# Stage A rebalanced across engines: layer normalisation moved from the Vector to the Scalar engine, rotary sum moved to GpSimd

A Trainium2 kernel in raw Bass, reviewed for correctness before it was run.

## The reference

~~~python
import numpy as np
import jax
import jax.numpy as jnp
def _softmax(x, axis=-1):
    return jax.nn.softmax(x, axis=axis)
def _gelu(x):
    return jax.nn.gelu(x, approximate=True)
def _silu(x):
    return jax.nn.silu(x)
def _sigmoid(x):
    return jax.nn.sigmoid(x)
def _layernorm(x, axis=-1, eps=1e-05):
    m = jnp.mean(x, axis=axis, keepdims=True)
    v = jnp.var(x, axis=axis, keepdims=True)
    return (x - m) / jnp.sqrt(v + eps)
def _scatter_add(tgt, idx, src, axis=0):
    return tgt.at[idx].add(src)
def _segment_sum(src, seg, n):
    return jax.ops.segment_sum(src, seg, n)
kernel_name = 'mk_prb_d1_jaxref_r4_92c536'
def setup_inputs(seed: int=0):
    np.random.seed(seed)
    _w = jnp.asarray
    def _L0_attn_setup():
        import jax, jax.numpy as jnp
        import numpy as np
        EMBED_DIM = 256
        NUM_HEADS = 16
        HEAD_DIM = EMBED_DIM // NUM_HEADS
        ROPE_BASE = 10000.0
        def rotate_half(x):
            d = x.shape[-1] // 2
            x1, x2 = (x[..., :d], x[..., d:])
            return jnp.concatenate((-x2, x1), axis=-1)
        key = jax.random.key(seed)
        k_x, k_wqkv, k_bqkv, k_wo, k_bo = jax.random.split(key, 5)
        C = EMBED_DIM
        x = jax.random.normal(k_x, (4, 512, C), dtype=jnp.float32)
        s = 1.0 / np.sqrt(C)
        W_qkv = jax.random.uniform(k_wqkv, (C, 3 * C), minval=-s, maxval=s, dtype=jnp.float32)
        b_qkv = jax.random.uniform(k_bqkv, (3 * C,), minval=-s, maxval=s, dtype=jnp.float32)
        W_out = jax.random.uniform(k_wo, (C, C), minval=-s, maxval=s, dtype=jnp.float32)
        b_out = jax.random.uniform(k_bo, (C,), minval=-s, maxval=s, dtype=jnp.float32)
        return {'x': x, 'W_qkv': W_qkv, 'b_qkv': b_qkv, 'W_out': W_out, 'b_out': b_out}
    _L0_attn_in = _L0_attn_setup()
    def _L0_ffn_setup():
        import jax, jax.numpy as jnp
        import numpy as np
        B, S, H = (2, 256, 256)
        E, F = (16, 128)
        G, TOPK_G, TOPK = (4, 2, 4)
        N_SHARED = 2
        ROUTE_SCALE = 1.0
        FS = N_SHARED * F
        def _gate(x, w_gate):
            T = x.shape[0]
            scores = jax.nn.sigmoid(x @ w_gate.T)
            sv = scores.reshape(T, G, E // G)
            group_scores = jax.lax.top_k(sv, 2)[0].sum(-1)
            top_groups = jax.lax.top_k(group_scores, TOPK_G)[1]
            allowed = jnp.zeros((T, G), dtype=bool).at[jnp.arange(T)[:, None], top_groups].set(True)
            masked = jnp.where(allowed[:, :, None], sv, -jnp.inf).reshape(T, E)
            _, idx = jax.lax.top_k(masked, TOPK)
            w = jnp.take_along_axis(scores, idx, axis=1)
            w = w / (w.sum(-1, keepdims=True) + 1e-06) * ROUTE_SCALE
            return (w, idx)
        def _swiglu(x, w1, w3, w2):
            return jax.nn.silu(x @ w1.T) * (x @ w3.T) @ w2.T
        key = jax.random.key(seed)
        ks = jax.random.split(key, 8)
        scale = 0.02
        return {'hidden_states': jax.random.normal(ks[0], (B, S, H), dtype=jnp.float32), 'w_gate': jax.random.normal(ks[1], (E, H), dtype=jnp.float32) * scale, 'w1_e': jax.random.normal(ks[2], (E, F, H), dtype=jnp.float32) * scale, 'w3_e': jax.random.normal(ks[3], (E, F, H), dtype=jnp.float32) * scale, 'w2_e': jax.random.normal(ks[4], (E, H, F), dtype=jnp.float32) * scale, 'w1_s': jax.random.normal(ks[5], (FS, H), dtype=jnp.float32) * scale, 'w3_s': jax.random.normal(ks[6], (FS, H), dtype=jnp.float32) * scale, 'w2_s': jax.random.normal(ks[7], (H, FS), dtype=jnp.float32) * scale}
    _L0_ffn_in = _L0_ffn_setup()
    _d = {'L0_attn_x': _L0_attn_in['x'], 'L0_attn_W_qkv': _L0_attn_in['W_qkv'], 'L0_attn_b_qkv': _L0_attn_in['b_qkv'], 'L0_attn_W_out': _L0_attn_in['W_out'], 'L0_attn_b_out': _L0_attn_in['b_out'], 'L0_ffn_w_gate': _L0_ffn_in['w_gate'], 'L0_ffn_w1_e': _L0_ffn_in['w1_e'], 'L0_ffn_w3_e': _L0_ffn_in['w3_e'], 'L0_ffn_w2_e': _L0_ffn_in['w2_e'], 'L0_ffn_w1_s': _L0_ffn_in['w1_s'], 'L0_ffn_w3_s': _L0_ffn_in['w3_s'], 'L0_ffn_w2_s': _L0_ffn_in['w2_s']}
    _x0 = _d['L0_attn_x']
    _d['L0_attn_x'] = jax.random.normal(jax.random.fold_in(jax.random.key(seed), 1), (4, 1024, 256), dtype=_x0.dtype)
    del _x0
    return _d
def reference(L0_attn_x, L0_attn_W_qkv, L0_attn_b_qkv, L0_attn_W_out, L0_attn_b_out, L0_ffn_w_gate, L0_ffn_w1_e, L0_ffn_w3_e, L0_ffn_w2_e, L0_ffn_w1_s, L0_ffn_w3_s, L0_ffn_w2_s):
    def _L0_attn_ref(x, W_qkv, b_qkv, W_out, b_out):
        import jax, jax.numpy as jnp
        import numpy as np
        EMBED_DIM = 256
        NUM_HEADS = 16
        HEAD_DIM = EMBED_DIM // NUM_HEADS
        ROPE_BASE = 10000.0
        def rotate_half(x):
            d = x.shape[-1] // 2
            x1, x2 = (x[..., :d], x[..., d:])
            return jnp.concatenate((-x2, x1), axis=-1)
        B, T, C = x.shape
        H, Dh = (NUM_HEADS, HEAD_DIM)
        qkv = (x @ W_qkv + b_qkv).reshape(B, T, 3, H, Dh).transpose(2, 0, 3, 1, 4)
        q, k, v = (qkv[0], qkv[1], qkv[2])
        inv_freq = 1.0 / ROPE_BASE ** (jnp.arange(0, Dh, 2, dtype=jnp.float32) / Dh)
        freqs = jnp.arange(T, dtype=jnp.float32)[:, None] * inv_freq[None, :]
        emb = jnp.concatenate((freqs, freqs), axis=-1)
        cos, sin = (jnp.cos(emb), jnp.sin(emb))
        q = q * cos + rotate_half(q) * sin
        k = k * cos + rotate_half(k) * sin
        scale = 1.0 / np.sqrt(Dh)
        attn = jax.nn.softmax(jnp.einsum('bhqd,bhkd->bhqk', q, k) * scale, axis=-1)
        out = jnp.einsum('bhqk,bhkd->bhqd', attn, v)
        out = out.transpose(0, 2, 1, 3).reshape(B, T, C)
        return out @ W_out + b_out
    def _L0_ffn_ref(hidden_states, w_gate, w1_e, w3_e, w2_e, w1_s, w3_s, w2_s):
        import jax, jax.numpy as jnp
        import numpy as np
        B, S, H = (2, 256, 256)
        E, F = (16, 128)
        G, TOPK_G, TOPK = (4, 2, 4)
        N_SHARED = 2
        ROUTE_SCALE = 1.0
        FS = N_SHARED * F
        def _gate(x, w_gate):
            T = x.shape[0]
            scores = jax.nn.sigmoid(x @ w_gate.T)
            sv = scores.reshape(T, G, E // G)
            group_scores = jax.lax.top_k(sv, 2)[0].sum(-1)
            top_groups = jax.lax.top_k(group_scores, TOPK_G)[1]
            allowed = jnp.zeros((T, G), dtype=bool).at[jnp.arange(T)[:, None], top_groups].set(True)
            masked = jnp.where(allowed[:, :, None], sv, -jnp.inf).reshape(T, E)
            _, idx = jax.lax.top_k(masked, TOPK)
            w = jnp.take_along_axis(scores, idx, axis=1)
            w = w / (w.sum(-1, keepdims=True) + 1e-06) * ROUTE_SCALE
            return (w, idx)
        def _swiglu(x, w1, w3, w2):
            return jax.nn.silu(x @ w1.T) * (x @ w3.T) @ w2.T
        shape = hidden_states.shape
        x = hidden_states.reshape(-1, H)
        weights, idx = _gate(x, w_gate)
        combine = (jax.nn.one_hot(idx, E, dtype=x.dtype) * weights[..., None]).sum(1)
        g = jax.nn.silu(jnp.einsum('th,efh->tef', x, w1_e))
        u = jnp.einsum('th,efh->tef', x, w3_e)
        routed = jnp.einsum('tef,ehf,te->th', g * u, w2_e, combine)
        shared = _swiglu(x, w1_s, w3_s, w2_s)
        return (routed + shared).reshape(shape)
    x = L0_attn_x
    xn = _layernorm(x, axis=-1)
    x = x + _L0_attn_ref(xn, L0_attn_W_qkv, L0_attn_b_qkv, L0_attn_W_out, L0_attn_b_out) + _L0_ffn_ref(xn, L0_ffn_w_gate, L0_ffn_w1_e, L0_ffn_w3_e, L0_ffn_w2_e, L0_ffn_w1_s, L0_ffn_w3_s, L0_ffn_w2_s)
    return x
_drawn_inputs = setup_inputs
def setup_inputs(seed=0):
    import zlib
    import numpy as np
    out = dict(_drawn_inputs(seed))
    spreads = {}
    factors = {'L0_attn_W_qkv': 5.048,
     'L0_ffn_w_gate': 8.0,
     'L0_ffn_w1_e': 8.0,
     'L0_ffn_w3_e': 8.0,
     'L0_ffn_w2_e': 8.0,
     'L0_ffn_w1_s': 3.383,
     'L0_ffn_w3_s': 3.348,
     'L0_ffn_w2_s': 3.351,
     'L0_attn_b_qkv': 3.683,
     'L0_attn_b_out': 7.065}
    for name, (base, spread) in spreads.items():
        noise = np.random.default_rng([zlib.crc32(name.encode()), seed]).standard_normal(out[name].shape)
        drawn = base * np.exp(spread * noise) if base else spread * noise
        out[name] = jnp.asarray(drawn.astype(out[name].dtype))
    for name, factor in factors.items():
        out[name] = (out[name] * factor).astype(out[name].dtype)
    return out
~~~

## The kernel before

This version passed the check below.

Parts that the change does not touch are left out, as marked.

~~~python
from contextlib import ExitStack
import numpy as np
import concourse.bass as bass
from concourse import mybir
F32 = mybir.dt.float32
BF16 = mybir.dt.bfloat16
F32R = mybir.dt.float32r
I32, U32 = mybir.dt.int32, mybir.dt.uint32
ALU = mybir.AluOpType
ACT = mybir.ActivationFunctionType
AX = mybir.AxisListType
P = 128
B, T, C = 4, 1024, 256
N = B * T
H, D = 16, 16
NT = N // P
TPB = T // P
CC = C // P
E, F = 16, 128
NS = 2
G, TOPG, TOPK = 4, 2, 4
NX = N * TOPK // P + E
RW = C + 1
EPS = 1e-5
ROPE_BASE = 10000.0
HG = 4
NG = B * H // HG
GR = HG * D
QH = T // 2
VW = D + 1
PARTS = 2
Q_PART = [0, 0, 1]
K_PART = [0, 1, 0]
TERMS = len(Q_PART)
KR = TERMS * D
MR = PARTS
LANE = 64
SCALE = D ** -0.5
# ... lines 39 to 42 left out
def wait_alone(eng, sem, n, passed):
    eng.wait_ge(sem, n)
    eng.sem_inc(passed, 1)
class Chain:
    def __init__(self, eng, sem, passed=None):
# ... lines 48 to 56 left out
    def follow(self, passed):
        if passed is None:
            self.eng.wait_ge(self.sem, self.base + self.n)
        else:
            wait_alone(self.eng, self.sem, self.base + self.n, passed)
def rounds(eng, n, emit):
    emit(0)
    with eng.Fori(1, n) as j:
        emit(j)
def steps(eng, n, per, total, work):
    deepest = max(lag for lag, _ in work)
    def round_(j, count=per):
        for s in range(count):
            for lag, part in work:
                k = j * per + s - lag
                if isinstance(k, int) and not 0 <= k < total:
                    continue
                part(k, (s - lag) % per, j + (s - lag) // per)
# ... lines 75 to 78 left out
def stage_a(nc, x, w_qkvg, b_qkv, rope, s_q, s_k, s_v, s_xn, keep, first):
    W = 3 * C + E
    with ExitStack() as ctx:
        sb = lambda n, s, d=F32: ctx.enter_context(nc.sbuf_tensor(n, s, d))
        ps = lambda n, s: ctx.enter_context(nc.psum_tensor(n, s, F32))
        sem = lambda n: ctx.enter_context(nc.semaphore(n))
        xs = sb("xs", [P, NT, C])
        wsb = sb("wsb", [P, CC, W])
        brow = sb("brow", [1, W])
        brest = sb("brest", [1, W])
        bparts = [sb(f"bpart{n}", [1, W], BF16) for n in range(3)]
        bias3 = sb("bias3", [3, W], BF16)
        ones3 = sb("ones3", [3, P], BF16)
        ropesb = sb("ropesb", [P, TPB, 2, D])
        ident = keep["ident"]
        bnst = sb("bnst", [P, NT, 6])
        mv = sb("mv", [P, NT, 2])
        var = sb("var", [P, NT])
        std = sb("std", [P, NT])
        rstd = sb("rstd", [P, NT])
        nwt = sb("nwt", [P, NT])
        xn = sb("xn_a", [P, 4, C])
        xt = sb("xt_a", [P, 2, CC, P])
        qks = sb("qks", [P, 2, 2 * C])
        rc = sb("rc", [P, 2, 2 * C])
        rs = sb("rs", [P, 2, 2 * C])
        qr = sb("qr", [P, 2, 2 * C])
        stg = sb("stg", [P, 2, PARTS, 4, 4 * P], F32R)
        vst = sb("vst", [P, 2, H, VW])
        lg = sb("lg", [P, NT, E])
        gb = {n: sb("g_" + n, sh) for n, sh in dict(
            ex=[P, TPB, E], sc=[P, TPB, E], hi=[P, TPB * G, 2], lo=[P, TPB * G, 2], m1=[P, TPB * G],
            m2=[P, TPB * G], gs=[P, TPB, G], gt=[P, TPB, G, G], ge=[P, TPB, G, G], lt4=[P, G, G],
            rank=[P, TPB, G], ok=[P, TPB, G], ms=[P, TPB, E], top=[P, TPB, 8], a=[P, TPB, PAD + E], bq=[P, TPB, PAD + E],
            c=[P, TPB, PAD + E], ex2=[P, TPB, PAD + E], cnt=[P, TPB], ws=[P, TPB],
            kth=[P, TOPK], mw=[P, TPB, TOPK, E]).items()}
        pT = [ps(f"pT{i}", [P, 512]) for i in range(2)]
        pQ = [ps(f"pQ{i}", [P, 512]) for i in range(2)]
        pV = [ps(f"pV{i}", [P, 512]) for i in range(2)]
        pR = [ps(f"pR{i}", [P, 512]) for i in range(2)]
        x_in = [sem(f"x_in{b}") for b in range(B)]
        w_in, c_in, b_in, b3_in = sem("w_in"), sem("c_in"), sem("b_in"), sem("b3_in")
        id_ok, ones_ok, bp_ok = sem("id_ok"), sem("ones_ok"), sem("bp_ok")
        b0_ok, brest_ok, stats_ok = sem("b0_ok"), sem("brest_ok"), sem("stats_ok")
        dve_own, pool_own = sem("dve_own_a"), sem("pool_own_a")
        var_ok, std_ok = sem("var_ok"), sem("std_ok")
        xn_ok, xT_ok, xt_ok = sem("xn_ok"), sem("xT_ok"), sem("xt_ok")
        qk_ok, qks_ok, vg_ok, vs_ok = sem("qk_ok"), sem("qks_ok"), sem("vg_ok"), sem("vs_ok")
        rc_ok, rs_ok, qr_ok, qrT_ok = sem("rc_ok"), sem("rs_ok"), sem("qr_ok"), sem("qrT_ok")
        p1_ok, p2_ok = sem("p1_ok"), sem("p2_ok")
        st_out = [sem(f"st_out{i}") for i in range(2)]
        v_out = [sem(f"v_out{i}") for i in range(2)]
        xn_out = [sem(f"xn_out{i}") for i in range(4)]
        lg_ok, ex_ok, ex_used = sem("lg_ok"), sem("ex_ok"), sem("ex_used")
        sel_ok, mats_ok = sem("sel_ok"), sem("mats_ok")
        passed, passed_dve = sem("passed_a"), sem("passed_dve_a")
        block = ctx.enter_context(nc.Block())
        x_tiles = x.rearrange("b (n p) c -> b p n c", p=P)
        TURN, PROJ, ROT, BACK = 2, 3, 4, 6
        @block.sync
        def _(sp):
            sp.dma_start(brow[:, 0:3 * C], b_qkv.rearrange("(a c) -> a c", a=1)).then_inc(b_in, 16)
            sp.dma_start(xs[:, 0:TPB, :], x_tiles[0]).then_inc(x_in[0], 16)
            sp.dma_start(wsb[:], w_qkvg.rearrange("(c p) n -> p c n", p=P)).then_inc(w_in, 16)
            for b in range(1, B):
                sp.dma_start(xs[:, b * TPB:(b + 1) * TPB, :], x_tiles[b]).then_inc(x_in[b], 16)
            sp.dma_start(ropesb[:], rope.rearrange("(n p) a d -> p n a d", p=P)).then_inc(c_in, 16)
            sp.wait_ge(bp_ok, 3)
            for n in range(3):
                sp.dma_start(bias3[n:n + 1, :], bparts[n][:]).then_inc(b3_in, 16)
            def store_xn(k, t, b):
                sp.wait_ge(xn_ok, k + 1)
                sp.dma_start(s_xn[bass.ds(k * P, P), :], xn[:, t % 4, :]).then_inc(xn_out[t % 4], 16)
            def store_v(k, t, b):
                sp.wait_ge(vs_ok, k + 1)
                sp.dma_start(s_v[bass.ds(k * P, P), :, :], vst[:, t % 2, :, :]).then_inc(v_out[t % 2], 16)
            def store_parts(k, t, b):
                if isinstance(k, int) and k == NT - BACK + 1:
                    for i in range(2):
                        sp.wait_ge(st_out[i], STORES * 16 * (B - 1))
# ... lines 159 to 164 left out
                for part in range(PARTS):
                    for blk in range(4):
                        heads = slice((blk % 2) * H // 2, (blk % 2 + 1) * H // 2)
                        if blk < 2:
                            dst = s_q[hh, bass.ds(b, 1), part, :, heads, :]
                        else:
                            dst = s_k[bass.ds(b, 1), part, :, heads, hh * QH:(hh + 1) * QH]
                        sp.dma_start(dst.rearrange("b d h t -> (b h) d t"), stg[:, hh, part, blk, :].bitcast(F32))\
                            .then_inc(st_out[hh], 16)
            steps(sp, B, TPB, NT, [(0, store_xn), (PROJ, store_v), (BACK, store_parts)])
            for i in range(2):
                sp.wait_ge(v_out[i], 16 * NT // 2)
            load_values(sp, s_v, first["vt"], 0, 0, first["v_in"])
            for i in range(2):
                sp.wait_ge(st_out[i], STORES * 16 * B)
                sp.wait_ge(xn_out[2 * i], 16 * NT // 4)
                sp.wait_ge(xn_out[2 * i + 1], 16 * NT // 4)
        @block.gpsimd
        def _(pool):
            own = Chain(pool, pool_own)
            own.link(nc.gpsimd.memset(ident[:], 0.0))
            nc.gpsimd.affine_select(out=ident[:], in_=ident[:], compare_op=ALU.not_equal, fill=1.0, base=0,
                                    pattern=[[-1, P]], channel_multiplier=1).then_inc(id_ok, 1)
            nc.gpsimd.memset(ones3[:], 1.0).then_inc(ones_ok, 1)
            nc.gpsimd.memset(vst[:], 1.0).then_inc(ones_ok, 1)
            nc.gpsimd.memset(keep["ones"][:], 1.0).then_inc(mats_ok, 1)
            below = keep["below"]
            own.link(nc.gpsimd.memset(below[:], 1.0))
            nc.gpsimd.affine_select(out=below[:], in_=below[:], compare_op=ALU.is_gt, fill=0.0, base=0,
                                    pattern=[[1, P]], channel_multiplier=-1).then_inc(mats_ok, 1)
            pool.wait_ge(mats_ok, 2)
            for buf in range(2):
                for par in range(2):
                    rows = slice(par * LANE + LANE // 2, (par + 1) * LANE)
                    nc.gpsimd.memset(first["kt"][buf][rows, :, :].bitcast(F32), -1.0).then_inc(mats_ok, 1)
            pool.wait_ge(mats_ok, 6)
            pool.wait_ge(c_in, 16)
            def sines(k, t, b):
                sl = t % 2
                pool.wait_ge(qks_ok, k + 1)
                need(pool, qr_ok, k - 1)
                src = qks[:, sl, :].rearrange("p (h d) -> p h d", d=D)
                dst = rs[:, sl, :].rearrange("p (h d) -> p h d", d=D)
                sn = ropesb[:, t, 1:2, :]
                hd = D // 2
                nc.gpsimd.tensor_tensor(dst[:, :, 0:hd], src[:, :, hd:D],
                                        sn[:, :, 0:hd].to_broadcast([P, 2 * H, hd]), ALU.mult)
                nc.gpsimd.tensor_tensor(dst[:, :, hd:D], src[:, :, 0:hd],
                                        sn[:, :, hd:D].to_broadcast([P, 2 * H, hd]), ALU.mult).then_inc(rs_ok, 1)
                nc.gpsimd.tensor_tensor(rc[:, sl, :].rearrange("p (h d) -> p h d", d=D), src,
                                        ropesb[:, t, 0:1, :].to_broadcast([P, 2 * H, D]), ALU.mult).then_inc(rc_ok, 1)
            steps(pool, B, TPB, NT, [(PROJ, sines)])
        @block.vector
        def _(dve):
            own = Chain(dve, dve_own)
            v = nc.vector
            v.memset(brow[:, 3 * C:W], 0.0).then_inc(b0_ok, 1)
            dve.wait_ge(bp_ok, 1)
            dve.wait_ge(b_in, 16)
            dve.wait_ge(b0_ok, 1)
            v.tensor_tensor(brest[:], brow[:], bparts[0][:], ALU.subtract).then_inc(brest_ok, 1)
            dve.wait_ge(bp_ok, 2)
            dve.wait_ge(brest_ok, 1)
            v.tensor_tensor(bparts[2][:], brest[:], bparts[1][:], ALU.subtract).then_inc(bp_ok, 1)
            def spread(t0, t1):
                for t in range(t0, t1):
                    last = v.bn_aggr(mv[:, t, :], bnst[:, t, :])
                own.link(last)
                v.tensor_scalar(var[:, t0:t1], mv[:, t0:t1, 1], EPS, None, ALU.add).then_inc(var_ok, 1)
            def inverse_root(t0, t1, n):
                dve.wait_ge(std_ok, n)
                r_, w_, v_ = rstd[:, t0:t1], nwt[:, t0:t1], var[:, t0:t1]
                own.link(v.reciprocal(r_, std[:, t0:t1]))
                own.link(v.tensor_tensor(w_, r_, r_, ALU.mult))
                own.link(v.tensor_tensor(w_, w_, v_, ALU.mult))
                own.link(v.tensor_scalar(w_, w_, -0.5, 1.5, ALU.mult, ALU.add))
                own.link(v.tensor_tensor(r_, r_, w_, ALU.mult))
            dve.wait_ge(x_in[0], 16)
            for t in range(TPB):
                last = v.bn_stats(bnst[:, t, :], xs[:, t, :])
            own.link(last)
            spread(0, TPB)
            inverse_root(0, TPB, 1)
            own.link(v.memset(gb["lt4"][:], 0.0))
            for n in ("bq", "a", "c", "ex2"):
                own.link(v.memset(gb[n][:, :, 0:PAD], 0.0))
            for g in range(1, G):
                own.link(v.memset(gb["lt4"][:, g, 0:g], 1.0))
            for n in range(TOPK):
                own.link(v.memset(gb["kth"][:, n:n + 1], n + 1.0))
            dve.wait_ge(c_in, 16)
            setup = own.n
            def other_stats(k, t, b):
                if not isinstance(k, int):
                    return
                if t < 6:
                    for n in range(TPB + 4 * t, TPB + 4 * t + 4):
                        dve.wait_ge(x_in[n // TPB], 16)
                        last = v.bn_stats(bnst[:, n, :], xs[:, n, :])
                    if t == 5:
                        last.then_inc(stats_ok, 1)
                if t == 6:
                    dve.wait_ge(stats_ok, 1)
                    for n in range(TPB, NT):
                        last = v.bn_aggr(mv[:, n, :], bnst[:, n, :])
                    last.then_inc(stats_ok, 1)
                    dve.wait_ge(stats_ok, 2)
                    v.tensor_scalar(var[:, TPB:NT], mv[:, TPB:NT, 1], EPS, None, ALU.add).then_inc(var_ok, 1)
                if t == 7:
                    own.base, own.n = setup, 0
                    inverse_root(TPB, NT, 2)
            def normalise(k, t, b):
                need(dve, xT_ok, k - 3)
                need(dve, xn_out[t % 4], (b * TPB // 4 + t // 4) * 16)
                pick = lambda a: a.rearrange("p a b -> p (a b)")
                v.tensor_scalar(xn[:, t % 4, :], pick(xs[:, bass.ds(k, 1), :]),
                                pick(mv[:, bass.ds(k, 1), 0:1]), rstd[:, bass.ds(k, 1)],
                                ALU.subtract, ALU.mult).then_inc(xn_ok, 1)
            def rotate(k, t, b):
                dve.wait_ge(rc_ok, k + 1)
                dve.wait_ge(rs_ok, k + 1)
                need(dve, qrT_ok, k - 1)
                v.tensor_tensor(qr[:, t % 2, :], rc[:, t % 2, :], rs[:, t % 2, :], ALU.add).then_inc(qr_ok, 1)
            def rest(k, t, b):
                dve.wait_ge(p1_ok, k + 1)
                c0 = (t % 4) * P
                v.tensor_tensor(stg[:, t // 4, 1, :, c0:c0 + P], pR[t % 2][:, :].rearrange("p (k n) -> p k n", k=4),
                                stg[:, t // 4, 0, :, c0:c0 + P].bitcast(F32), ALU.subtract).then_inc(p2_ok, 1)
            def routing(k, t, b):
                if t == 3:
                    own.base, own.n = setup + ROOT_LINKS + b * ROUTE_LINKS, 0
                for piece in {3: (0, 1), 4: (2, 3), 5: (4, 5), 6: (6,), 7: (7,)}.get(t, ()):
                    route(nc, dve, own, gb, keep, b, piece, ex_ok, ex_used, sel_ok, passed_dve)
                assert t != TPB - 1 or own.n == ROUTE_LINKS, own.n
            steps(dve, B, TPB, NT, [(0, normalise), (0, other_stats), (BACK, rest), (ROT, rotate), (TPB, routing)])
            own.base, own.n = setup + ROOT_LINKS + B * ROUTE_LINKS, 0
            dve.wait_ge(sel_ok, B)
            own.link(v.tensor_reduce(keep["cntf"][:], keep["sel"][:].rearrange("p n e -> p e n"), AX.X, ALU.add))
            v.tensor_copy(keep["cnt"][:], keep["cntf"][:])
        @block.scalar
        def _(act):
            act.wait_ge(b_in, 16)
            act.wait_ge(b0_ok, 1)
            nc.scalar.activation(bparts[0][:], brow[:], ACT.Copy).then_inc(bp_ok, 1)
            act.wait_ge(brest_ok, 1)
            nc.scalar.activation(bparts[1][:], brest[:], ACT.Copy).then_inc(bp_ok, 1)
            act.wait_ge(ones_ok, 2)
            act.wait_ge(var_ok, 1)
            nc.scalar.activation(std[:, 0:TPB], var[:, 0:TPB], ACT.Sqrt).then_inc(std_ok, 1)
            def root(k, t, b):
                if isinstance(k, int) and t == 6:
                    act.wait_ge(var_ok, 2)
                    nc.scalar.activation(std[:, TPB:NT], var[:, TPB:NT], ACT.Sqrt).then_inc(std_ok, 1)
            def turn(k, t, b):
                act.wait_ge(xT_ok, k + 1)
                need(act, vg_ok, k - 1)
                nc.scalar.activation(xt[:, t % 2, :, :], pT[t % 2][:, 0:C].rearrange("p (c n) -> p c n", c=CC),
                                     ACT.Copy).then_inc(xt_ok, 1)
            def take(k, t, b):
                act.wait_ge(qk_ok, k + 1)
                need(act, qr_ok, k - 1)
                nc.scalar.activation(qks[:, t % 2, :], pQ[t % 2][:, :], ACT.Copy).then_inc(qks_ok, 1)
                act.wait_ge(vg_ok, k + 1)
                need(act, v_out[t % 2], (b * TPB // 2 + t // 2) * 16)
                nc.scalar.activation(vst[:, t % 2, :, 0:D],
                                     pV[t % 2][:, 0:C].rearrange("p (h d) -> p h d", d=D), ACT.Copy)\
                    .then_inc(vs_ok, 1)
                nc.scalar.activation(lg[:, bass.ds(k, 1), :], pV[t % 2][:, C:C + E].unsqueeze(1), ACT.Copy)\
                    .then_inc(lg_ok, 1)
                if t == TPB - 1:
                    act.wait_ge(lg_ok, k + 1)
                    need(act, ex_used, b)
                    nc.scalar.activation(gb["ex"][:], lg[:, bass.ds(b * TPB, TPB), :], ACT.Exp, scale=-1.0)\
                        .then_inc(ex_ok, 1)
            def part1(k, t, b):
                act.wait_ge(qrT_ok, k + 1)
                if t % 4 == 0:
                    need(act, st_out[t // 4], b * STORES * 16)
                c0 = (t % 4) * P
                nc.scalar.activation(stg[:, t // 4, 0, :, c0:c0 + P],
                                     pR[t % 2][:, :].rearrange("p (k n) -> p k n", k=4), ACT.Copy)\
                    .then_inc(p1_ok, 1)
            steps(act, B, TPB, NT, [(0, root), (BACK, part1), (TURN, turn), (PROJ, take)])
        @block.tensor
        def _(pe):
            pe.wait_ge(id_ok, 1)
            pe.wait_ge(ones_ok, 1)
            pe.wait_ge(w_in, 16)
            pe.wait_ge(b3_in, 48)
            def turn(k, t, b):
                pe.wait_ge(xn_ok, k + 1)
                need(pe, xt_ok, k - 1)
                for c in range(CC):
                    mm = pe.transpose(pT[t % 2][:, c * P:(c + 1) * P], xn[:, t % 4, c * P:(c + 1) * P], ident[:])
                mm.then_inc(xT_ok, 1)
            def project(k, t, b):
                pe.wait_ge(xt_ok, k + 1)
# ... lines 362 to 369 left out
                for c in range(CC):
                    mm = pe.matmul(pV[t % 2][:, 0:C + E], xt[:, t % 2, c, :], wsb[:, c, 2 * C:W],
                                   start=False, stop=(c == CC - 1))
                mm.then_inc(vg_ok, 1)
            def back(k, t, b):
                pe.wait_ge(qr_ok, k + 1)
                need(pe, p2_ok, k - 1)
                for blk in range(4):
                    mm = pe.transpose(pR[t % 2][:, blk * P:(blk + 1) * P], qr[:, t % 2, blk * P:(blk + 1) * P],
                                      ident[:])
                mm.then_inc(qrT_ok, 1)
            steps(pe, B, TPB, NT, [(BACK, back), (TURN, turn), (PROJ, project)])
ROOT_LINKS, ROUTE_LINKS = 5, 42
STORES = 4 * PARTS
PAD = 8
def route(nc, dve, own, gb, keep, b, piece, ex_ok, ex_used, sel_ok, passed):
    v = nc.vector
    tt = lambda o, x, y, op: own.link(v.tensor_tensor(o, x, y, op))
    bc = lambda a, shape: a.to_broadcast(shape)
    hi, lo, gs = gb["hi"], gb["lo"], gb["gs"]
    rows = bass.ds(b * TPB, TPB)
    if piece == 0:
        dve.wait_ge(ex_ok, b + 1)
        own.link(v.tensor_scalar(gb["sc"][:], gb["ex"][:], 1.0, None, ALU.add))
        v.reciprocal(gb["sc"][:], gb["sc"][:]).then_inc(ex_used, 1)
# ... lines 395 to 404 left out
    if piece == 2:
# ... lines 406 to 408 left out
        tt(gb["ge"][:], other, mine, ALU.is_equal)
        tt(gb["ge"][:], gb["ge"][:], bc(gb["lt4"][:].unsqueeze(1), [P, TPB, G, G]), ALU.mult)
        tt(gb["gt"][:], gb["gt"][:], gb["ge"][:], ALU.add)
        own.link(v.tensor_reduce(gb["rank"][:], gb["gt"][:], AX.X, ALU.add))
        own.link(v.tensor_scalar(gb["ok"][:], gb["rank"][:], float(TOPG), None, ALU.is_lt))
    if piece == 3:
        ok = bc(gb["ok"][:].unsqueeze(3), [P, TPB, G, E // G])
        g4 = lambda n: gb[n][:].rearrange("p n (g q) -> p n g q", g=G)
        tt(g4("ms"), g4("sc"), ok, ALU.mult)
        own.link(v.tensor_scalar(gb["ok"][:], gb["ok"][:], -1.0, None, ALU.add))
        own.link_alone(v.tensor_tensor(g4("ms"), g4("ms"), ok, ALU.add), passed)
# ... lines 420 to 422 left out
    if piece == 4:
# ... lines 424 to 426 left out
        own.link(v.tensor_reduce(gb["cnt"][:], gb["a"][:, :, PAD:], AX.X, ALU.add))
        own.link(v.tensor_scalar(gb["cnt"][:], gb["cnt"][:], -1.0, float(TOPK), ALU.mult, ALU.add))
    if piece == 5:
        running_count(v, own, gb, "bq")
        tt(gb["c"][:, :, PAD:], gb["ms"][:], bc(gb["cnt"][:].unsqueeze(2), [P, TPB, E]), ALU.is_le)
        tt(gb["bq"][:, :, PAD:], gb["bq"][:, :, PAD:], gb["c"][:, :, PAD:], ALU.mult)
        tt(gb["a"][:, :, PAD:], gb["a"][:, :, PAD:], gb["bq"][:, :, PAD:], ALU.add)
        v.tensor_copy(keep["sel"][:, rows, :], gb["a"][:, :, PAD:]).then_inc(sel_ok, 1)
    if piece == 6:
        running_count(v, own, gb, "a")
        mk, k3 = keep["mk"][:, rows, :, :], [P, TPB, TOPK, E]
        own.link(v.tensor_tensor(gb["mw"][:], bc(gb["ms"][:].unsqueeze(2), k3),
                                 bc(gb["kth"][:].unsqueeze(1).unsqueeze(3), k3), ALU.is_equal))
        tt(mk, gb["mw"][:], bc(gb["a"][:, :, PAD:].unsqueeze(2), k3), ALU.mult)
    if piece == 7:
        k3 = [P, TPB, TOPK, E]
# ... lines 443 to 453 left out
QUADS = 16
KC = T // P
LOAD, LATE = 16 * 8, 16 * 4
AHEAD = 20
SWITCH = (32 - AHEAD) // 2
ROWS1, ROWS0 = SWITCH, SWITCH + 8
ORDER = [2, 0, 1, 3]
# ... lines 461 to 536 left out
Q_RUNS = [(0, 1, 2), (1, 1, 1)]
K_RUNS = [(0, 2, 1), (0, 1, 1)]
# ... lines 539 to 554 left out
def stage_b(nc, s_q, s_k, s_v, s_o, s_xn, s_xg, w13, w2, w_out, b_out, keep, first):
    with ExitStack() as ctx:
        sb = lambda n, s, d=F32: ctx.enter_context(nc.sbuf_tensor(n, s, d))
        sem = lambda n: ctx.enter_context(nc.semaphore(n))
# ... lines 559 to 569 left out
        pm = [ctx.enter_context(nc.psum_tensor(f"pm{i}", [P, 2, 512], F32)) for i in range(2)]
        pst = [ctx.enter_context(nc.psum_tensor(f"pst{i}", [P, 512], F32)) for i in range(3)]
        po = ctx.enter_context(nc.psum_tensor("po", [P, 512], F32))
# ... lines 573 to 603 left out
        FIRST = AHEAD + 1
        FIRST_ROWS = 18
        before = [sum(len(uses(i)) for i in range(k)) for k in range(QUADS + 1)]
        PER = before[QUADS]
# ... lines 608 to 667 left out
        @block.gpsimd
        def _(pool):
            own = Chain(pool, pool_own, passed)
            planned = Chain(pool, plan_own, passed)
            plan_counters(nc, planned, plan, counters_ok)
            def split(n, half, last_use):
                own.base, own.n = n, 0
                wait_alone(pool, mx_free, last_use + 1, passed)
                whole = mx[:, half, :].rearrange("p (u c) -> p u c", u=2)
                own.link(nc.gpsimd.tensor_copy(mp[:, half, :, 0, :], whole))
                nc.gpsimd.tensor_tensor(mp[:, half, :, 1, :], whole, mp[:, half, :, 0, :].bitcast(F32), ALU.subtract)\
                    .then_inc(mp_ok, 1)
            def fetch(n, sl, uses):
                if not (isinstance(uses, int) and uses == 0):
                    wait_alone(pool, plan_out[sl], 64 * uses, passed)
                pool.dma_start(plan["rows"][:, sl, 0, 0:C], s_xn[bass.ds(n * P, P), :]).then_inc(row_in[sl], 16)
            def send(n, sl, uses):
                nc.gpsimd.tensor_copy(plan["slot"][:, sl, :], keep["where"][:, bass.ds(n * TOPK, TOPK)])\
                    .then_inc(slot_ok, 1)
                nc.gpsimd.tensor_copy(plan["rows"][:, sl, :, C:RW], plan["tok"][:, bass.ds(n, 1), :].rearrange("p a k -> p k a"))\
                    .then_inc(slot_ok, 1)
                wait_alone(pool, row_in[sl], 16 * (uses + 1), passed)
                nc.gpsimd.tensor_copy(plan["rows"][:, sl, 1:TOPK, 0:C],
                                      plan["rows"][:, sl, 0:1, 0:C].to_broadcast([P, TOPK - 1, C])).then_inc(slot_ok, 1)
                wait_alone(pool, slot_ok, 3 * (n + 1), passed)
                for k in range(TOPK):
                    pool.indirect_dma_start(
                        out=s_xg, out_offset=bass.IndirectOffsetOnAxis(ap=plan["slot"][:, sl, k:k + 1], axis=0),
                        in_=plan["rows"][:, sl, k, :], in_offset=None).then_inc(plan_out[sl], 16)
            split(0, 0, 15)
            plan_offsets(nc, planned, plan, nt_ok, sums_ok)
            plan_pads(nc, planned, plan, keep, pads_ok, inside_ok)
            def send_pads():
                for r in range(2):
                    ids = plan["jt"][:, r * 8:(r + 1) * 8].rearrange("p (a k) -> p a k", a=2)
                    planned.link(nc.gpsimd.tensor_copy(plan["rows"][:, :, :, C], ids))
                    for c in range(8):
                        pool.indirect_dma_start(
                            out=s_xg, in_=plan["rows"][:, c // 4, c % 4, :], in_offset=None,
                            out_offset=bass.IndirectOffsetOnAxis(ap=plan["vacant"][:, r * 8 + c:r * 8 + c + 1], axis=0))\
                            .then_inc(pads_out, 16)
                    wait_alone(pool, pads_out, 128 * (r + 1), passed)
            def body(j):
                for gg in range(2):
                    g = j * 2 + gg
                    for half in (1, 0):
# ... lines 714 to 722 left out
                        elif i == 0:
                            wait_alone(pool, keep_ok, 2, passed)
                            plan_places(nc, planned, plan, keep)
                        elif i == 1:
# ... lines 727 to 731 left out
            for i in range(2):
                wait_alone(pool, plan_out[i], 64 * NT // 2, passed)
        @block.scalar
        def _(act):
            def body(j):
                for gg in range(2):
                    g = j * 2 + gg
                    for k in range(QUADS):
                        q = g * QUADS + k
                        need(act, pv_ok, q - 1)
                        for i in range(4):
                            act.wait_ge(st_ok, q * 4 + i + 1)
                            nc.scalar.activation(pr[:, (k % 2) * 4 + ORDER[i], :], pst[bank(gg, k, i)][:, :], ACT.Exp,
                                                 scale=SCALE).then_inc(exp_ok, 1)
                            if k % 8 == 1 and i == 0:
                                u = 2 * g + k // 8 - 1
# ... lines 748 to 760 left out
        def _(dve):
# ... lines 762 to 766 left out
            def maxrows(use, slot, half, sent):
                dve.wait_ge(mx_full, use + 1)
                need(dve, mrow_in[half], 32 * sent)
                nc.vector.tensor_copy(mrow[:, half, :], pm[slot][0:16 * PARTS, 0, 0:P]).then_inc(mx_free, 1)
            def normalise(use, slot, half, u, outs):
                dve.wait_ge(mx_full, use + 1)
                o = pm[slot][:, 0, :].rearrange("p (m w) -> p m w", w=32)
# ... lines 774 to 776 left out
                nc.vector.tensor_tensor(on[:, half, :, :, :].rearrange("p n h d -> p (n h) d"), o[:, :, 0:D],
                                        rec[:].unsqueeze(2).to_broadcast([P, 16, D]), ALU.mult).then_inc(mx_free, 1)
            planned = Chain(dve, plan_dve)
            for use in range(FIRST):
# ... lines 781 to 920 left out
BUF_D, EARLY = 8, 4
# ... lines 922 to 927 left out
def stage_c(nc, x, s_xn, s_o, s_xg, s_y, keep):
    PER, HALF = 8, 4
    with ExitStack() as ctx:
        sb = lambda n, s, d=F32: ctx.enter_context(nc.sbuf_tensor(n, s, d))
        sem = lambda n: ctx.enter_context(nc.semaphore(n))
# ... lines 933 to 941 left out
        pT, pG, pH, pY = ([ctx.enter_context(nc.psum_tensor(f"c_{n}{i}", [P, 512], F32)) for i in range(2)]
# ... lines 943 to 950 left out
        UP, HT, DOWN = 1, 3, 4
        @block.sync
        def _(sp):
            for k in range(EARLY):
                load_token_tile(sp, x, s_xn, s_o, keep, k, k)
            def load(k, t, j):
                need(sp, xT_ok, k - PER + 1)
                need(sp, slot_ok, k - PER + 1)
                sp.dma_start(xg[:, t, :], s_xg[bass.ds(k * P, P), :]).then_inc(g_in[t], 16)
            steps(sp, NX // PER, PER, NX, [(0, load)])
        @block.gpsimd
        def _(pool):
            def place(k, t, j):
                wait_alone(pool, g_in[t], 16 * (j + 1), passed)
                if not isinstance(j, int):
                    wait_alone(pool, y_out[t % 4], 16 * (2 * j + t // 4 - 1), passed)
                nc.gpsimd.tensor_copy(slot[:, t:t + 1], xg[:, t, C:RW]).then_inc(slot_ok, 1)
            def store(k, t, j):
                wait_alone(pool, slot_ok, k + 1, passed)
                wait_alone(pool, ys_ok, k + 1, passed)
                pool.indirect_dma_start(
                    out=s_y, out_offset=bass.IndirectOffsetOnAxis(ap=slot[:, t:t + 1], axis=0),
                    in_=ys[:, t % 4, :], in_offset=None).then_inc(y_out[t % 4], 16)
            steps(pool, NX // PER, PER, NX, [(DOWN, store), (0, place)])
            for i in range(4):
                wait_alone(pool, y_out[i], 16 * NX // 4, passed)
        @block.scalar
        def _(act):
            def turned(k, t, j):
                act.wait_ge(xT_ok, k + 1)
                need(act, gu_ok, k - 1)
                nc.scalar.activation(xt[:, t % 2, :, :], pT[t % 2][:, 0:C].rearrange("p (c n) -> p c n", c=CC),
# ... lines 983 to 1005 left out
        def _(pe):
            pe.wait_ge(keep["w_in"], 64)
            LOOK = 4
# ... lines 1009 to 1012 left out
            def chosen(t):
                return bass.ds(pe.snap(expert[t], min_val=0, max_val=E - 1), 1)
            def turn(k, t, j):
                pe.wait_ge(g_in[t], 16 * (j + 1))
                need(pe, xt_ok, k - 1)
                for c in range(CC):
                    mm = pe.transpose(pT[t % 2][:, c * P:(c + 1) * P], xg[:, t, c * P:(c + 1) * P], ident[:])
                mm.then_inc(xT_ok, 1)
            def up(k, t, j):
                pe.wait_ge(xt_ok, k + 1)
# ... lines 1023 to 1039 left out
def stage_d(nc, x, s_xn, s_o, s_y, out, keep):
    PER, HALF, BUF = 8, 4, BUF_D
    used = lambda t, j, n: j * PER // n + t // n
    with ExitStack() as ctx:
        sb = lambda n, s, d=F32: ctx.enter_context(nc.sbuf_tensor(n, s, d))
        sem = lambda n: ctx.enter_context(nc.semaphore(n))
# ... lines 1046 to 1055 left out
        pT, pG, pH, pA = ([ctx.enter_context(nc.psum_tensor(f"d_{n}{i}", [P, 512], F32)) for i in range(2)]
# ... lines 1057 to 1065 left out
        UP, HT, SUM, DOWN = 1, 3, 3, 4
        @block.sync
        def _(sp):
# ... lines 1069 to 1078 left out
            def store(k, t, j):
                sp.wait_ge(ys_ok, k + 1)
                sp.dma_start(od[bass.ds(k * P, P), :], ys[:, t % 2, :]).then_inc(y_out[t % 2], 16)
            steps(sp, NT // PER, PER, NT, [(0, load), (0, load_y), (DOWN + 1, store)])
            for i in range(2):
                sp.wait_ge(y_out[i], 16 * NT // 2)
        @block.scalar
        def _(act):
            def turned(k, t, j):
                act.wait_ge(xT_ok, k + 1)
                need(act, pa_ok, k - BUF + 1)
                nc.scalar.activation(xot[:, t % BUF, :, :], pT[t % 2][:, :].rearrange("p (k n) -> p k n", k=4), ACT.Copy)\
# ... lines 1091 to 1099 left out
        def _(dve):
# ... lines 1101 to 1112 left out
            def gated(k, t, j):
                dve.wait_ge(sg_ok, k + 1)
                need(dve, hT_ok, k - 1)
                v.tensor_tensor(hb[:, t % 2, :, :],
                                pG[t % 2][:, :].rearrange("p (s g f) -> p s g f", s=NS, g=2)[:, :, 1, :],
                                sg[:, t % 2, :, :], ALU.mult).then_inc(hb_ok, 1)
            def combine(k, t, j):
                own.base, own.n = k * TOPK, 0
# ... lines 1121 to 1133 left out
        def _(pe):
            def turn(k, t, j):
                pe.wait_ge(in_ok[t % BUF], 48 * (used(t, j, BUF) + 1))
                need(pe, xt_ok, k - 1)
                for n in range(4):
                    mm = pe.transpose(pT[t % 2][:, n * P:(n + 1) * P],
                                      xo[:, t % BUF, n // 2, (n % 2) * P:(n % 2 + 1) * P], ident[:])
                mm.then_inc(xT_ok, 1)
            def up(k, t, j):
                pe.wait_ge(xt_ok, k + 1)
# ... lines 1144 to 1165 left out
def program(nc, x, w_qkvg, b_qkv, rope, w13, w2, w_out, b_out, out):
    s_q = nc.dram_tensor("s_q", [2, B, PARTS, D, H, QH], F32).ap()
    s_k = nc.dram_tensor("s_k", [B, PARTS, D, H, T], F32).ap()
    s_v = nc.dram_tensor("s_v", [N, H, VW], F32).ap()
    s_xn = nc.dram_tensor("s_xn", [N, C], F32).ap()
    s_o = nc.dram_tensor("s_o", [N, C], F32).ap()
    s_xg = nc.dram_tensor("s_xg", [NX * P, RW], F32).ap()
    s_y = nc.dram_tensor("s_y", [N * TOPK + E * P, C], F32).ap()
    with ExitStack() as ctx:
        sb = lambda n, shape, d=F32: ctx.enter_context(nc.sbuf_tensor(n, shape, d))
        keep = dict(
# ... lines 1177 to 1186 left out
            in_ok=[ctx.enter_context(nc.semaphore(f"in_ok{i}")) for i in range(BUF_D)],
            w_in=ctx.enter_context(nc.semaphore("w_in_c")))
        first = dict(
            qt=sb("qt0", [P, 2, HG // 2, QH], F32R), kt=[sb(f"kt{i}", [P, HG // 2, T], F32R) for i in range(2)],
            vt=sb("vt0", [P, KC, HG * VW]),
            qk_in=ctx.enter_context(nc.semaphore("qk_in0")),
            late_in=ctx.enter_context(nc.semaphore("late_in0")), v_in=ctx.enter_context(nc.semaphore("v_in0")))
# ... lines 1194 to 1205 left out
def kernel(L0_attn_x, L0_attn_W_qkv, L0_attn_b_qkv, L0_attn_W_out, L0_attn_b_out, L0_ffn_w_gate, L0_ffn_w1_e,
# ... lines 1207 to 1223 left out
    aps = {n: nc.dram_tensor(n, v.shape, mybir.dt.from_np(v.dtype), kind="ExternalInput").ap()
           for n, v in arrays.items()}
    out = nc.dram_tensor("out", [B, T, C], F32, kind="ExternalOutput").ap()
# ... lines 1227 to 1229 left out
~~~

## The change

The change takes two per-tile jobs off the Vector engine in the first stage. Normalisation becomes one Scalar-engine activation, `Identity` with per-partition `scale=rstd` and `bias=shift`, where `shift` is minus the mean times the inverse root, computed once per statistics batch. The sum of the cosine and sine halves moves to GpSimd, which already produces both, so a hand-off disappears. The Vector engine keeps the statistics, the rest parts and the routing.

~~~diff
--- before.py
+++ after.py
@@ -96,8 +96,9 @@
         var = sb("var", [P, NT])
         std = sb("std", [P, NT])
         rstd = sb("rstd", [P, NT])
         nwt = sb("nwt", [P, NT])
+        shift = sb("shift", [P, NT])
         xn = sb("xn_a", [P, 4, C])
         xt = sb("xt_a", [P, 2, CC, P])
         qks = sb("qks", [P, 2, 2 * C])
         rc = sb("rc", [P, 2, 2 * C])
@@ -120,9 +121,9 @@
         w_in, c_in, b_in, b3_in = sem("w_in"), sem("c_in"), sem("b_in"), sem("b3_in")
         id_ok, ones_ok, bp_ok = sem("id_ok"), sem("ones_ok"), sem("bp_ok")
         b0_ok, brest_ok, stats_ok = sem("b0_ok"), sem("brest_ok"), sem("stats_ok")
         dve_own, pool_own = sem("dve_own_a"), sem("pool_own_a")
-        var_ok, std_ok = sem("var_ok"), sem("std_ok")
+        var_ok, std_ok, root_ok = sem("var_ok"), sem("std_ok"), sem("root_ok")
         xn_ok, xT_ok, xt_ok = sem("xn_ok"), sem("xT_ok"), sem("xt_ok")
         qk_ok, qks_ok, vg_ok, vs_ok = sem("qk_ok"), sem("qks_ok"), sem("vg_ok"), sem("vs_ok")
         rc_ok, rs_ok, qr_ok, qrT_ok = sem("rc_ok"), sem("rs_ok"), sem("qr_ok"), sem("qrT_ok")
         p1_ok, p2_ok = sem("p1_ok"), sem("p2_ok")
@@ -201,9 +202,8 @@
             pool.wait_ge(c_in, 16)
             def sines(k, t, b):
                 sl = t % 2
                 pool.wait_ge(qks_ok, k + 1)
-                need(pool, qr_ok, k - 1)
                 src = qks[:, sl, :].rearrange("p (h d) -> p h d", d=D)
                 dst = rs[:, sl, :].rearrange("p (h d) -> p h d", d=D)
                 sn = ropesb[:, t, 1:2, :]
                 hd = D // 2
@@ -212,8 +212,12 @@
                 nc.gpsimd.tensor_tensor(dst[:, :, hd:D], src[:, :, 0:hd],
                                         sn[:, :, hd:D].to_broadcast([P, 2 * H, hd]), ALU.mult).then_inc(rs_ok, 1)
                 nc.gpsimd.tensor_tensor(rc[:, sl, :].rearrange("p (h d) -> p h d", d=D), src,
                                         ropesb[:, t, 0:1, :].to_broadcast([P, 2 * H, D]), ALU.mult).then_inc(rc_ok, 1)
+                pool.wait_ge(rs_ok, k + 1)
+                pool.wait_ge(rc_ok, k + 1)
+                need(pool, qrT_ok, k - 1)
+                nc.gpsimd.tensor_tensor(qr[:, sl, :], rc[:, sl, :], rs[:, sl, :], ALU.add).then_inc(qr_ok, 1)
             steps(pool, B, TPB, NT, [(PROJ, sines)])
         @block.vector
         def _(dve):
             own = Chain(dve, dve_own)
@@ -238,8 +242,11 @@
                 own.link(v.tensor_tensor(w_, r_, r_, ALU.mult))
                 own.link(v.tensor_tensor(w_, w_, v_, ALU.mult))
                 own.link(v.tensor_scalar(w_, w_, -0.5, 1.5, ALU.mult, ALU.add))
                 own.link(v.tensor_tensor(r_, r_, w_, ALU.mult))
+                own.link(v.scalar_tensor_tensor(out=shift[:, t0:t1], in0=mv[:, t0:t1, 0], scalar=-1.0, in1=r_,
+                                                op0=ALU.mult, op1=ALU.mult))
+                dve.sem_inc(root_ok, 1)
             dve.wait_ge(x_in[0], 16)
             for t in range(TPB):
                 last = v.bn_stats(bnst[:, t, :], xs[:, t, :])
             own.link(last)
@@ -272,20 +279,8 @@
                     v.tensor_scalar(var[:, TPB:NT], mv[:, TPB:NT, 1], EPS, None, ALU.add).then_inc(var_ok, 1)
                 if t == 7:
                     own.base, own.n = setup, 0
                     inverse_root(TPB, NT, 2)
-            def normalise(k, t, b):
-                need(dve, xT_ok, k - 3)
-                need(dve, xn_out[t % 4], (b * TPB // 4 + t // 4) * 16)
-                pick = lambda a: a.rearrange("p a b -> p (a b)")
-                v.tensor_scalar(xn[:, t % 4, :], pick(xs[:, bass.ds(k, 1), :]),
-                                pick(mv[:, bass.ds(k, 1), 0:1]), rstd[:, bass.ds(k, 1)],
-                                ALU.subtract, ALU.mult).then_inc(xn_ok, 1)
-            def rotate(k, t, b):
-                dve.wait_ge(rc_ok, k + 1)
-                dve.wait_ge(rs_ok, k + 1)
-                need(dve, qrT_ok, k - 1)
-                v.tensor_tensor(qr[:, t % 2, :], rc[:, t % 2, :], rs[:, t % 2, :], ALU.add).then_inc(qr_ok, 1)
             def rest(k, t, b):
                 dve.wait_ge(p1_ok, k + 1)
                 c0 = (t % 4) * P
                 v.tensor_tensor(stg[:, t // 4, 1, :, c0:c0 + P], pR[t % 2][:, :].rearrange("p (k n) -> p k n", k=4),
@@ -295,9 +290,9 @@
                     own.base, own.n = setup + ROOT_LINKS + b * ROUTE_LINKS, 0
                 for piece in {3: (0, 1), 4: (2, 3), 5: (4, 5), 6: (6,), 7: (7,)}.get(t, ()):
                     route(nc, dve, own, gb, keep, b, piece, ex_ok, ex_used, sel_ok, passed_dve)
                 assert t != TPB - 1 or own.n == ROUTE_LINKS, own.n
-            steps(dve, B, TPB, NT, [(0, normalise), (0, other_stats), (BACK, rest), (ROT, rotate), (TPB, routing)])
+            steps(dve, B, TPB, NT, [(0, other_stats), (BACK, rest), (TPB, routing)])
             own.base, own.n = setup + ROOT_LINKS + B * ROUTE_LINKS, 0
             dve.wait_ge(sel_ok, B)
             own.link(v.tensor_reduce(keep["cntf"][:], keep["sel"][:].rearrange("p n e -> p e n"), AX.X, ALU.add))
             v.tensor_copy(keep["cnt"][:], keep["cntf"][:])
@@ -314,8 +309,16 @@
             def root(k, t, b):
                 if isinstance(k, int) and t == 6:
                     act.wait_ge(var_ok, 2)
                     nc.scalar.activation(std[:, TPB:NT], var[:, TPB:NT], ACT.Sqrt).then_inc(std_ok, 1)
+            def normalise(k, t, b):
+                if t == 0:
+                    act.wait_ge(root_ok, 1 if isinstance(k, int) and k == 0 else 2)
+                need(act, xT_ok, k - 3)
+                need(act, xn_out[t % 4], (b * TPB // 4 + t // 4) * 16)
+                pick = lambda a: a.rearrange("p a b -> p (a b)")
+                nc.scalar.activation(xn[:, t % 4, :], pick(xs[:, bass.ds(k, 1), :]), ACT.Identity,
+                                     bias=shift[:, bass.ds(k, 1)], scale=rstd[:, bass.ds(k, 1)]).then_inc(xn_ok, 1)
             def turn(k, t, b):
                 act.wait_ge(xT_ok, k + 1)
                 need(act, vg_ok, k - 1)
                 nc.scalar.activation(xt[:, t % 2, :, :], pT[t % 2][:, 0:C].rearrange("p (c n) -> p c n", c=CC),
@@ -343,9 +346,9 @@
                 c0 = (t % 4) * P
                 nc.scalar.activation(stg[:, t // 4, 0, :, c0:c0 + P],
                                      pR[t % 2][:, :].rearrange("p (k n) -> p k n", k=4), ACT.Copy)\
                     .then_inc(p1_ok, 1)
-            steps(act, B, TPB, NT, [(0, root), (BACK, part1), (TURN, turn), (PROJ, take)])
+            steps(act, B, TPB, NT, [(0, root), (0, normalise), (BACK, part1), (TURN, turn), (PROJ, take)])
         @block.tensor
         def _(pe):
             pe.wait_ge(id_ok, 1)
             pe.wait_ge(ones_ok, 1)
@@ -378,9 +381,9 @@
                     mm = pe.transpose(pR[t % 2][:, blk * P:(blk + 1) * P], qr[:, t % 2, blk * P:(blk + 1) * P],
                                       ident[:])
                 mm.then_inc(qrT_ok, 1)
             steps(pe, B, TPB, NT, [(BACK, back), (TURN, turn), (PROJ, project)])
-ROOT_LINKS, ROUTE_LINKS = 5, 42
+ROOT_LINKS, ROUTE_LINKS = 6, 42
 STORES = 4 * PARTS
 PAD = 8
 def route(nc, dve, own, gb, keep, b, piece, ex_ok, ex_used, sel_ok, passed):
     v = nc.vector
~~~

## The check

The check is the build for the chip, then a run in the instruction-level simulator with its race detector on. The run must end, and the outputs must be finite and agree with the reference within bounds. The ways it can end:

A. it passes
B. a data race: two accesses to the same memory (SBUF, PSUM or DRAM) that nothing orders, a PSUM bank conflict among them
C. a semaphore race: a wait that different increments can meet, or an increment or clear that is not ordered with a wait and can change what the wait sees
D. deadlock or hang: instructions wait on each other for ever, whether the build finds the cycle, the simulator stops, or the run times out
E. NaN or inf turns up in an output or on the way
F. wrong values: finite, but they differ from the reference by more than the check allows
G. a read of memory that was never written or still holds another tile's data, or an access out of bounds
H. the build refuses the kernel: no space, an operand or instruction that the hardware rules do not allow, or a check of the builder such as low-precision accumulation
I. the chip stops the program with an error

## The review, before the run

**`rstd` and `shift` (DVE writes, ACT reads).** The new `scalar_tensor_tensor` is wrapped in `own.link`, which, as its other uses show, increments and then waits. `dve.sem_inc(root_ok, 1)` therefore fires only after the write has completed, although it is a sequencer increment.
- ACT waits for 1 at k = 0. It waits for 2 at every later t = 0, including the loop trips, where `k` is not an int.
- Columns 0:8 come from the setup call and 8:32 from round 0, t = 7, so all 32 are written before use. While ACT reads columns 0 to 7, DVE writes only 8:32.

**`xs` on ACT.** ACT has no `x_in` wait of its own. DVE waits `x_in[0]` before the first `root_ok`, and `x_in[1..3]` in `other_stats` before the second. The order carries over through `root_ok`.

**Chain counts.** `inverse_root` now has six links, and `ROOT_LINKS` is 6. `setup = own.n` is measured after the first call, so it absorbs the extra link. The second call ends at setup+6, and routing for b starts at setup+6+42b. The tail uses the same base.

**`xn` (4 slots).** Tile k overwrites the slot of tile k-4. `need(act, xT_ok, k - 3)` covers the PE read. `(b * TPB // 4 + t // 4) * 16` covers exactly the k//4 earlier stores of that slot. Both guards moved unchanged.

**`rs`, `rc` on Pool.** This is the doubtful removal: `need(pool, qr_ok, k - 1)` is gone.
- Sines(k) overwrites the slot that the add of tile k-2 read.
- Between them, tile k-1 executes `pool.wait_ge(rs_ok, k)` and the matching `rc_ok` wait.
- The instructions that raise those counts follow the add of k-2 on the same in-order engine, so that add has finished. The old code already let the second `rs` instruction's increment stand for the first.
- The read after write inside a tile has explicit waits at k+1. Each Q7 core reads only its own partitions.

**`qr` and `qks`.** Pool writes `qr` slot k%2 after `need(pool, qrT_ok, k - 1)`, so PE has finished back(k-2). ACT refills `qks` after `qr_ok >= k-1`. The add that raises it waited for both products, so the `qks` reads of tile k-2 are done.

**Deadlock.**
- ACT step s begins with normalise(s), which needs PE turn(s-4), at PE step s-2. That needs normalise(s-4) and ACT turn(s-6), both in earlier ACT steps.
- ACT take(k+2), at step k+5, needs Pool's add(k). That needs PE back(k-2), at PE step k+4, and then DVE rest(k-4), fed by ACT step k+2.
- ACT root(6) needs DVE step 6 statistics, which precede rest(0). DVE step 7 needs `std_ok` 2 from that root, and ACT step 8 needs `root_ok` 2. Every edge points backwards.

**Semaphores.** `root_ok` has one producer, with two ordered increments. `qr_ok` and `xn_ok` each keep one producer, now Pool and ACT respectively. No wait can be met by competing increments.

**PSUM.** Bank users and guards are unchanged. DVE reads `pR` only after `p1_ok`, and PE reuses it after `p2_ok`.

**Operands and space.** The Trainium skill page "ScalarE: Activation LUTs" allows scale and bias as per-partition pointers and lists identity among the filler functions of every set. Register-held offsets on both pointers are new here for ACT, though the old DVE `tensor_scalar` had the same three dynamic operands. `shift` costs 128 bytes per partition, and part of the allocation is not visible.

**Numerics.** `x*rstd - mean*rstd` differs from the old form by about an fp32 rounding, since the mean of 256 normals is small. Only a near-tie in the top-k choice could amplify it, and that is unlikely.

The least trusted place is the activation with two register-addressed pointer operands. The dropped `qr_ok` wait comes next.

Chances: A 85%, B 4%, C 1%, D 2%, E 0.5%, F 2.5%, G 0.5%, H 4%, I 0.5%.

Forecast: A

## The result

The version passed the check. It also gave the right result on a Trainium2 chip.

## An earlier try

An earlier version of this change failed with a data race:

~~~text
RaceCondition: Single-core race (core 0)
READ(shift) without proper synchronization with prior op WRITE(shift) which is DVE instruction #94, but this READ is only synchronized with DVE instructions through #87.
Prior Instruction I-705 : DVE TensorScalarPtr wait:S[dve_own_a]>=25 out=[dt.float32@shift_set+8:[[32, 128], [1, 24]]] in=[dt.float32@mv_set+16:[[64, 128], [2, 24]], -1, dt.float32@rstd_set+8:[[32, 128], [1, 24]]] op0=AluOpType.mult reverse0=False op1=AluOpType.mult reverse1=False apply_transpose=False is_tensor_scalar_addr=False is_scalar_tensor_tensor=True is_tensor_tensor_scan=False negate_second_output=False  update:S[dve_own_a]++1
Current Instruction I-1172 : ACT Activation out=[dt.float32@xn_a_set:[[1024, 128], [1, 256]]] in=[dt.float32@xs_set:R[Activation_tmp_1164][[8192, 128], [1, 256]], dt.float32@shift_set:R[Activation_tmp_1168][[32, 128], [1, 1]], dt.float32@rstd_set:R[Activation_tmp_1170][[32, 128], [1, 1]], 0] func=ActivationFunctionType.Identity  update:S[xn_ok]++1
  F
~~~

From that version to this one:

~~~diff
--- before.py
+++ after.py
@@ -305,20 +305,20 @@
             nc.scalar.activation(bparts[1][:], brest[:], ACT.Copy).then_inc(bp_ok, 1)
             act.wait_ge(ones_ok, 2)
             act.wait_ge(var_ok, 1)
             nc.scalar.activation(std[:, 0:TPB], var[:, 0:TPB], ACT.Sqrt).then_inc(std_ok, 1)
             def root(k, t, b):
                 if isinstance(k, int) and t == 6:
                     act.wait_ge(var_ok, 2)
                     nc.scalar.activation(std[:, TPB:NT], var[:, TPB:NT], ACT.Sqrt).then_inc(std_ok, 1)
             def normalise(k, t, b):
-                if isinstance(k, int) and k in (0, TPB):
-                    act.wait_ge(root_ok, 1 + k // TPB)
+                if t == 0:
+                    act.wait_ge(root_ok, 1 if isinstance(k, int) and k == 0 else 2)
                 need(act, xT_ok, k - 3)
                 need(act, xn_out[t % 4], (b * TPB // 4 + t // 4) * 16)
                 pick = lambda a: a.rearrange("p a b -> p (a b)")
                 nc.scalar.activation(xn[:, t % 4, :], pick(xs[:, bass.ds(k, 1), :]), ACT.Identity,
                                      bias=shift[:, bass.ds(k, 1)], scale=rstd[:, bass.ds(k, 1)]).then_inc(xn_ok, 1)
             def turn(k, t, b):
                 act.wait_ge(xT_ok, k + 1)
                 need(act, vg_ok, k - 1)
                 nc.scalar.activation(xt[:, t % 2, :, :], pT[t % 2][:, 0:C].rearrange("p (c n) -> p c n", c=CC),
~~~

## Which parts matter

Each of these was run through the same check:

- the change without its part at lines 216 to 242 (from `steps(pool, B, TPB, NT, [(PROJ, sines)])`) of the kernel before: deadlocked ("DeadlockException: Deadlock detected! / simulate(): machine quiescent with 60 timeline(s) still parked — deadlock: /   core 0 I-1004: parked on SemWait { wait: SyncWait { sync_type: semaphore, id: 130, ant_name: Some("root_ok"), wait_mode: sem_ge_imm, wait_value: Some(1), wait_reg: None }, receive_overhead_ns: 8 }")
- the change without its part at lines 276 to 287 (from `def normalise(k, t, b):`) of the kernel before: passed the check

## Why

The riskiest place is the second batch of `rstd` and `shift`, and the earlier try decides it. DVE writes columns 8 to 31 in `inverse_root(TPB, NT, 2)`, at t = 7 of round 0, then runs `dve.sem_inc(root_ok, 1)` for the second time. ACT reads those columns from tile 8 on.

The earlier try guarded this with `if isinstance(k, int) and k in (0, TPB):`. At lag 0, `steps` emits only round 0 with a Python integer. The remaining rounds come from `with eng.Fori(1, n) as j:`, so at lag 0 the integer values of `k` end at 7. The case `k == TPB` never came up while the program was built, and the wait for 2 was never emitted.

The message fits. The write is the 24-column `shift` output, and the read has register offsets, so it comes from the loop body. ACT's order reached only DVE instruction #87. Counting from 1, with no number for waits or the `sem_inc`, #87 is the `var` update at t = 6. #88 is then `rest` of tile 0, and #89 to #94 are the six links of the second `inverse_root`. ACT's latest ordering with DVE was thus the second `var_ok` increment, which `root` waits for.

The present line tests `t == 0`, and `t` is an integer in every emission. It asks for `1 if isinstance(k, int) and k == 0 else 2`, so each loop trip contains the wait for 2. After the first trip that wait is met already. Asking for 2 at k = 0 would have hung: the second increment lies behind DVE's `rest` of tile 0, which needs ACT work of step 6 (not run).

The run without lines 216 to 242 shows the other side. Those lines take in two insertions: Pool's waits and sum, and the `shift` link with `dve.sem_inc(root_ok, 1)` in `inverse_root`. The wait on `root_ok` stands in ACT's `normalise`. With the increment left out, ACT parks on `root_ok` at 1 and nothing raises it.

The chain counts hold. Setup makes 2 links, then 6, 1, 4, 3 and 4, which is 20. The sixth link of the second root waits for 25, exactly as printed: `wait:S[dve_own_a]>=25`. Routing starts at 26, which is `setup + ROOT_LINKS` with 6. Had `ROOT_LINKS` stayed at 5, the routing's waits on that chain would each have asked for one too few (not run).

On Pool, dropping `need(pool, qr_ok, k - 1)` is covered. Tile k rewrites the `rs` and `rc` slots that the add of tile k-2 read. Before that, tile k-1 passes `pool.wait_ge(rs_ok, k + 1)` with its own index. The instruction that raises this count stands after the add of k-2 on the same engine. `need(pool, qrT_ok, k - 1)` protects `qr` from PE's transposes. Without it, the add could overwrite a slot still being read (not run).

The order of the DVE list matters too. `(0, other_stats)` stands before `(BACK, rest)`, so at step 6 DVE raises `var_ok` before it waits for `p1_ok`. On ACT, `root` stands before `part1`. With the DVE pair swapped, `rest` of tile 0 would wait for ACT's `part1`, which stands behind `root`, and `root` would wait for `var_ok` (not run).

The run without lines 276 to 287 passed because it only leaves the old `normalise` and `rotate` functions in place. The new `steps` list no longer calls them.

The evidence does not isolate the dropped `qr_ok` wait. The bodies of `Chain.link` and `need` are left out, so their behaviour is inferred from their uses. The numerical margin and any speed gain are not shown.

## On a chip

This version is stated to have given the right result on a Trainium2 chip, so the usual open question is answered for that run. The Trainium skill page "GPSIMD Engine Reference" says consecutive Pool instructions are not a barrier between the Q7 cores; by the code, the moved sum keeps to matching partitions and has explicit waits. Speed on the chip, and margins on other inputs, rest on nothing shown.

## The review in hindsight

The forecast was right. The deciding step was: "It waits for 2 at every later t = 0, including the loop trips, where `k` is not an int." That is exactly the point on which the earlier try failed, and the review settled it by asking what type `k` has in each emission.

The chain count was sound as well: setup absorbs the extra link, and the second root ends at setup+6. The printed wait value of 25 agrees with it.

The weak spot is the ranking. The review named "the activation with two register-addressed pointer operands" as least trusted. The race message shows an activation with the same register-held operands already in simulation, so that form was not the obstacle. The place that had broken was the `root_ok` wait inside a partly unrolled loop. The review closed that place in one line and then moved its doubt elsewhere. On the dropped `qr_ok` wait its argument stands, though no run tests that part alone.

## What to carry to other kernels

When a loop emits its first round with Python integers and the rest with a loop variable, check every `isinstance(k, int)` guard against the values `k` really takes in each emission. A condition that names the first tile of the second round can silently emit nothing; here the missing wait showed up as a race. When a job moves to another engine, find a wait on the new engine for each batch of its inputs, and the increment that meets it: in the runs above a missing wait raced, and a run that left out the increment, along with the Pool sum, deadlocked on the wait for it.
